# A change to a kernel

A Trainium2 kernel in raw Bass. Each change is traced through the code before it is run; then its result is given, and at the end why.

## The inputs

From the reference program:

~~~python
kernel_name = 'mk_vit_tower_cls_d2_tok_img1024_r4_274b4b'
~~~

The reference program's inputs, by name, type and shape:

~~~text
x: float32 [64, 3, 64, 64]
cls_tok: float32 [1, 1, 256]
L0_tok_W: float32 [768, 256]
L0_attn_Wr: float32 [256, 256]
L0_attn_Wk: float32 [256, 256]
L0_attn_Wv: float32 [256, 256]
L0_attn_Wo: float32 [256, 256]
L0_attn_r_mu: float32 [256]
L0_attn_k_mu: float32 [256]
L0_attn_v_mu: float32 [256]
L0_attn_w: float32 [256]
L0_attn_u: float32 [256]
L0_ffn_gate_w: float32 [1024, 256]
L0_ffn_up_w: float32 [1024, 256]
L0_ffn_down_w: float32 [256, 1024]
L0_ffn_s_in: float32 [1]
L0_ffn_s_in_down: float32 [1]
L1_attn_Wq: float32 [256, 1024]
L1_attn_Wk: float32 [256, 1024]
L1_attn_Wv: float32 [256, 1024]
L1_attn_Wo: float32 [1024, 256]
L1_attn_bo: float32 [256]
L1_ffn_gate_w: float32 [64, 256]
L1_ffn_gate_b: float32 [64]
L1_ffn_w1: float32 [64, 176, 256]
L1_ffn_w2: float32 [64, 256, 176]
L1_ffn_w3: float32 [64, 176, 256]
L1_ffn_ws1: float32 [352, 256]
L1_ffn_ws2: float32 [256, 352]
L1_ffn_ws3: float32 [352, 256]
~~~

## The kernel

This version passes the check below. Parts that the changes do not touch are left out, as marked.

~~~python
from contextlib import ExitStack
import concourse.bass as bass
from concourse import mybir
F32 = mybir.dt.float32
BF16 = mybir.dt.bfloat16
F32R = mybir.dt.float32r
I32 = mybir.dt.int32
U32 = mybir.dt.uint32
ALU = mybir.AluOpType
ACT = mybir.ActivationFunctionType
AX = mybir.AxisListType
RMAX = bass.bass_isa.ReduceOp.max
P = 128
B, T, D = 64, 17, 256
N = B * T
NT = -(-N // P)
DC = D // P
CH = 4
CW = N // CH
CB = B // CH
PF = 768 // P
# ... lines 22 to 29 left out
HPF = 6
# ... lines 31 to 33 left out
GW = 4 * T
SLOT = 32
E, TOPK, CAP = 64, 6, 128
EI = 176
# ... lines 38 to 44 stand in the diff
    a = ap.unsqueeze(axis)
    shape = list(a.shape)
    shape[axis] = n
    return a.broadcast_to(shape)
def need(eng, semaphore, count):
    if not (isinstance(count, int) and count <= 0):
# ... lines 51 to 66 stand in the diff
    def restart(self, at=0):
        self.at = at
    def cut(self, shape, dt=F32):
        n = 1
        for x in shape[1:]:
            n *= x
        words = n if dt != BF16 else -(-n // 2)
        a = self.tile[0:shape[0], self.at:self.at + words]
        self.at += words
        assert self.at <= self.words, (self.at, self.words)
        if dt != F32:
            a = a.bitcast(dt)[:, 0:n]
        if len(shape) == 3:
            a = a.rearrange("p (a b) -> p a b", a=shape[1])
        if len(shape) == 4:
            a = a.rearrange("p (a b c) -> p a b c", a=shape[1], b=shape[2])
        return a
def build(nc, A, out):
    with ExitStack() as ctx:
        def sem(name):
            return ctx.enter_context(nc.semaphore(name))
        def sems(name, n):
            return [sem(f"{name}{i}") for i in range(n)]
        def sb(name, shape, dt=F32):
            return ctx.enter_context(nc.sbuf_tensor(name, shape, dt))
        ps = ctx.enter_context(nc.psum_tensor("ps", [P, 8, 512], F32))
        h = sb("h", [P, NT, D])
        nTl = sb("nTl", [P, DC, N], F32R)
        xn = sb("xn", [P, NT, D])
        ident = sb("ident", [P, P])
# ... lines 97 to 106 left out
        gs6 = sb("gs6", [P, 5])
        gin = sb("gin", [P, 5])
        gil = sb("gil", [P, 5])
# ... lines 110 to 120 stand in the diff
        reg1 = Region(early.enter_context(nc.sbuf_tensor("region1", [P, R1W], F32)), R1W)
# ... lines 122 to 133 left out
        reg2 = Region(early.enter_context(nc.sbuf_tensor("region2", [P, R2W], F32)), R2W)
# ... lines 135 to 191 left out
        shared_w2 = reg1.cut([P, 3, D])
        gate_w = reg1.cut([P, DC, E])
        gate_at = reg1.at - DC * E
        gate_b = reg1.cut([P, E])
        w13_at = reg1.at
# ... lines 197 to 237 stand in the diff
            if at > spot[0]:
                sb("skip_" + name, [P, at - spot[0]])
            spot[0] = at + words
# ... lines 241 to 248 left out
        nTh = cuts(at_word(0, DC * N, "nTh"), 0, [DC, N])
# ... lines 250 to 254 left out
        gate_l = cuts(at_word(R1 + gate_at, DC * E, "gate_low"), 0, [DC, E])
# ... lines 256 to 259 left out
        wpair_h = [cuts(high, k * 3 * DC * P, [3, DC, P]) for k in range(2)]
# ... lines 261 to 268 stand in the diff
        s_cls = sem("s_cls")
        s_tokw = sem("s_tokw")
        s_patch = sems("s_patch", 3)
# ... lines 272 to 280 left out
        ln_low = {k: sem(f"ln_low{k}") for k in (2, 3)}
# ... lines 282 to 343 left out
        s_h3 = sem("s_h3")
        s_shi = sem("s_shi")
# ... lines 346 to 379 stand in the diff
        s_w1h = sem("s_w1h")
# ... lines 381 to 383 left out
        s_eh = sem("s_eh")
        s_ehtr = sem("s_ehtr")
# ... lines 386 to 397 stand in the diff
        def tiles(x, a, b):
            return x[:, a:b, :] if b < NT else x[0:rows(a), a, :]
        LN_PARTS = [(0, 6), (6, NT)]
        RKV = [(1, 0), (2, 0), (0, 0), (1, 1), (2, 1), (0, 1)]
        groups = [(0, 2), (2, 4), (4, 6), (6, 8), (8, 9)]
        @block.sync
        def _(sp):
# ... lines 405 to 418 left out
            sp.dma_start(rvec, A["rvec"]).then_inc(s_rw, 16)
# ... lines 420 to 427 stand in the diff
            sp.wait_ge(s_wT, 6)
# ... lines 429 to 440 left out
            for e in range(4):
                sp.dma_start(w13[e], A["moe_w13"][e]).then_inc(s_w13[e], 16)
                sp.dma_start(w2[e], A["moe_w2"][e]).then_inc(s_w2[e], 16)
            sp.dma_start(bo, A["bo"].partition_broadcast(P)).then_inc(s_bo, 16)
            for n in range(2, HP):
                sp.wait_ge(s_qk, 2 * (n - 2) + 1)
# ... lines 447 to 453 stand in the diff
                             A["moe_w13"][bass.ds(e, 1)].rearrange("e p c n -> p (e c) n")).then_inc(s_w13[m], 16)
            def load2(e, m):
# ... lines 456 to 464 stand in the diff
                for m in range(4):
                    load13(i + m, (2 + m) % 4)
                    load2(i + m - 2, m)
            for e in range(E - 2, E):
                load13(e, e % 4)
# ... lines 470 to 482 stand in the diff
            nc.gpsimd.memset(ident[:, :], 0.0).then_inc(s_const, 1)
# ... lines 484 to 487 left out
            nc.gpsimd.affine_select(out=ident[:, :], in_=ident[:, :], compare_op=ALU.not_equal, fill=1.0, base=0,
                                    pattern=[[-1, P]], channel_multiplier=1).then_inc(s_ident, 1)
# ... lines 490 to 497 left out
            def ln(k, part):
# ... lines 499 to 511 stand in the diff
                nc.gpsimd.partition_all_reduce(wmx_all[:, m:m + 1], wmx[:, m:m + 1], P, RMAX).then_inc(s_wmxa, 1)
# ... lines 513 to 603 left out
            def spread(n, j):
                pool.wait_ge(s_prT, n + 1)
                for q in range(4):
                    r = slice(SLOT * q, SLOT * q + SLOT)
                    nc.gpsimd.tensor_copy(pbd[j][r, :, q * T:(q + 1) * T], prT[r, :, 0:T]).then_inc(s_spread, 1)
                    pool.wait_ge(s_spread, 4 * n + q + 1)
            for n in range(HP):
                spread(n, n % 2)
# ... lines 612 to 652 stand in the diff
        def _(pe):
            def ln(k, lo=0, hi=len(groups)):
                pe.wait_ge(s_ident, 2)
                for g in range(lo, hi):
                    a, b = groups[g]
                    pe.wait_ge(ln_xn[k], b)
                    if g >= 2:
                        pe.wait_ge(ln_nT[k] if k < 2 else ln_low[k], g - 1)
                    for t in range(a, b):
                        for c in range(DC):
                            last = nc.tensor.transpose(
                                ps[:, g % 2, c * 256 + (t - a) * P:c * 256 + (t - a) * P + rows(t)],
                                xn[0:rows(t), t, c * P:(c + 1) * P], ident[0:rows(t), 0:rows(t)])
                    last.then_inc(ln_tr[k], 1)
            def product(out, parts_a, parts_b, first, last):
                nc.tensor.matmul(out, parts_a[0], parts_b[0], start=first, stop=False)
                nc.tensor.matmul(out, parts_a[0], parts_b[1], start=False, stop=False)
                return nc.tensor.matmul(out, parts_a[1], parts_b[0], start=False, stop=last)
# ... lines 671 to 846 left out
            for t in range(NT):
                if t < 4:
                    project(t, HP - 1, HP)
# ... lines 850 to 877 stand in the diff
                for u in range(2):
                    n = 2 * k + u
                    if n >= 4:
                        pe.wait_ge(s_sh_ev, n - 3)
                    for c in range(DC):
                        cs = slice(q * CW, (q + 1) * CW)
# ... lines 884 to 903 stand in the diff
                    need(pe, s_xbl, e - 1)
# ... lines 905 to 919 stand in the diff
                    need(pe, s_eh, n - 1)
# ... lines 921 to 932 left out
                if not known or 0 <= n - 2 < E:
# ... lines 934 to 936 left out
                    need(pe, s_yb, e - 1)
                    for c in range(2):
# ... lines 939 to 954 stand in the diff
# ... lines 955 to 960 left out
            def ln(k, lo=0, hi=len(groups)):
                for g in range(lo, hi):
                    a, b = groups[g]
                    act.wait_ge(ln_tr[k], g + 1)
                    w = (b - 1 - a) * P + rows(b - 1)
                    nc.scalar.activation((nT if k < 2 else nTh)[:, :, a * P:a * P + w],
                                         ps[:, g % 2, :].rearrange("p (c n) -> p c n", c=DC)[:, :, 0:w],
                                         ACT.Copy).then_inc(ln_nT[k], 1)
# ... lines 969 to 989 left out
            def decays(o):
                for j in range(2):
# ... lines 992 to 998 stand in the diff
                for q in range(CH):
                    act.wait_ge(s_rkv, n + 1)
                    src = ps[:, 2 + n % 6, 0:CW]
                    cs = slice(q * CW, (q + 1) * CW)
# ... lines 1003 to 1108 left out
            for n in range(HP + 1):
                if n + 1 < HP:
                    high_part(n + 1, (n + 1) % 2)
                if n == HP:
# ... lines 1113 to 1115 left out
                    nc.scalar.activation(gate_h, gate_w, ACT.Copy).then_inc(s_shi, 1)
                move(n, n % 2)
# ... lines 1118 to 1128 stand in the diff
                m = SIC[k // CH][1] - SIC[k // CH][0]
                if k >= 3:
                    act.wait_ge(s_hsh, k - 2)
# ... lines 1132 to 1146 stand in the diff
                    need(act, s_eh13, e - 1)
                    nc.scalar.activation(xbT_h[k % 2], ps[:, k % 2, 0:2 * P].rearrange("p (c n) -> p c n", c=DC),
                                         ACT.Copy).then_inc(s_xbT, 1)
                    act.wait_ge(s_w13[k], 4 * (e - k) + 16)
                    nc.scalar.activation(w13_h[k % 2], w13[k], ACT.Copy).then_inc(s_w1h, 1)
                if not known or 0 <= n - 1 < E:
                    e, k = n - 1, (m - 1) % 4
                    act.wait_ge(s_ehtr, e + 1)
                    need(act, s_y, e - 1)
                    nc.scalar.activation(ehT[k % 2], ps[0:EH, 4, 0:2 * P].rearrange("p (c n) -> p c n", c=2),
                                         ACT.Copy).then_inc(s_ehT, 1)
                if not known or 0 <= n < E:
                    act.wait_ge(s_eh13, n + 1)
                    need(act, s_eh, n - 1)
                    nc.scalar.activation(es[m % 2], ps[:, 2 + m % 2, 0:EI], ACT.Silu).then_inc(s_es, 1)
# ... lines 1162 to 1168 stand in the diff
        @block.vector
        def _(dve):
            chain = [0]
            def link(ins):
                chain[0] += 1
                ins.then_inc(s_dve, 1)
                dve.wait_ge(s_dve, chain[0])
# ... lines 1176 to 1230 left out
            def round_weight(m):
                dve.wait_ge(s_wdiv, m + 1)
                if m == 2:
# ... lines 1234 to 1240 stand in the diff
            link(V.reciprocal(gin[:, 3:5], gsc[:, 3:5]))
# ... lines 1242 to 1255 left out
            dve.wait_ge(s_tokmm, NT)
# ... lines 1257 to 1263 stand in the diff
                for c in range(DC):
                    dve.wait_ge(s_shift, 2 * i + c + 1)
                    V.scalar_tensor_tensor(out=mix[s][:, c, :], in0=nT[:, c, :], scalar=rvec[:, s, c:c + 1],
                                           in1=mix[s][:, c, :], op0=ALU.mult, op1=ALU.add).then_inc(s_mix, 1)
# ... lines 1268 to 1394 left out
            def softmax(n, j):
                for half in range(2):
                    dve.wait_ge(s_qk, 2 * n + half + 1)
                    for hd in range(2):
                        bias = alibi[:, 2 * n + hd, :] if isinstance(n, int) else \
                            alibi[:, bass.ds(2 * n + hd, 1), :].rearrange("p a b -> p (a b)")
                        for q in range(4):
                            r = slice(SLOT * q, SLOT * q + SLOT)
                            s0 = GT * hd + 8 * half
                            last = V.tensor_tensor(
# ... lines 1405 to 1438 left out
            for part, (a, b) in enumerate(LN_PARTS):
                for t in range(a, b):
# ... lines 1441 to 1443 left out
                    dve.wait_ge(s_h3, t + 1)
                    ln_stats(t)
                if part == 0:
                    ln_norm(3, 0)
# ... lines 1448 to 1459 stand in the diff
            link(V.tensor_tensor(prob, lg, bc(gsum, 2, E), ALU.mult))
            link(V.tensor_tensor(rank, prob, bc(gate_b, 1, NT), ALU.add))
# ... lines 1462 to 1507 stand in the diff
                    need(dve, s_eh13, e - 1)
                    V.tensor_tensor(xbT_l[k % 2], ps[:, k % 2, 0:2 * P].rearrange("p (c n) -> p c n", c=DC),
# ... lines 1510 to 1533 stand in the diff
    from concourse import mybir as mb
# ... lines 1535 to 1537 left out
    cols = np.zeros((768, 64, 17), np.float32)
# ... lines 1539 to 1555 left out
    table = np.where(i >= j, slope[:, None, None] * (i - j).astype(np.float32), np.float32(-1e30))
    lay |= {
# ... lines 1558 to 1560 left out
        "alibi": np.tile(table.astype(np.float32).transpose(1, 0, 2), (4, 1, 1)),
    }
    w13 = np.concatenate([g["L1_ffn_w1"], g["L1_ffn_w3"]], 1).transpose(0, 2, 1)
    lay |= {
        "moe_w13": w13.reshape(64, 2, 128, 352).transpose(0, 2, 1, 3),
        "moe_w2": g["L1_ffn_w2"].transpose(0, 2, 1).reshape(64, 2, 88, 256).transpose(0, 2, 1, 3),
        "shared_w": np.stack([g["L1_ffn_ws1"].T, g["L1_ffn_ws3"].T]),
# ... lines 1568 to 1573 stand in the diff
    A = {k: nc.dram_tensor(k, v.shape, mb.dt.from_np(v.dtype), kind="ExternalInput").ap() for k, v in lay.items()}
    out = nc.dram_tensor("out_0_dram", (1088, 256), mb.dt.float32, kind="ExternalOutput").ap()
# ... lines 1576 to 1578 left out
~~~

## The check

Each version is built for the chip and then run in the instruction-level simulator with its race detector on. The run must end, and the outputs must be finite and agree with the reference within bounds. A version can fail by a data race, a semaphore race, a deadlock, NaN or inf, wrong values, a read of memory that it has not written, or a refusal by the build. The simulator fills memory that was never written with NaN and refuses most reads of bytes that still belong to an earlier tile. The race detector takes semaphore waits and drains, with what follows from them, as order. Queue order serves between TensorE's matmuls and transposes, except in the row-tile case below; on another engine it does not order a compute instruction's write after an earlier compute instruction's read, whatever the distance. It also counts as data races, when nothing orders them, two engines on one PSUM bank and 32-partition quadrant, reads included; two matmuls from different row tiles of one tiling mode into one bank and quadrant; and two Pool instructions in which different Q7 cores both read or both write the same 16 partitions, the cores being counted from each operand's start partition. A wait on an engine's compute instruction covers its earlier compute instructions. Most reads of SBUF or PSUM bytes last written under another tensor's name are refused, padding included.

## Change 1, to the kernel above

~~~diff
--- before.py
+++ after.py
@@ -38,7 +38,11 @@
 EH = EI // 2
 SI = 2 * EI
 SIC = [(0, 128), (128, 256), (256, 352)]
-SKIP = 4096
+SKIP = 8192
+EB = 8
+SG = CAP // EB
+XW = D + E + E // 2
+G_MAGIC = 1.5 * 2.0 ** 23
 def rows(t):
     return min(P, N - t * P)
 def bc(ap, axis, n):
@@ -51,16 +55,16 @@
         eng.wait_ge(semaphore, count)
 def first_steps(step):
     for n in range(-4, -1):
-        step(n, n % 4)
+        step(n, n // EB, n % EB)
 def run_steps(eng, step):
-    lo, hi = 4, E - 4
+    lo, hi = EB, E - 2 * EB
     for n in range(-1, lo):
-        step(n, n % 4)
-    with eng.Fori(lo, hi - 3, 4) as i:
-        for m in range(4):
-            step(i + m, m)
+        step(n, n // EB, n % EB)
+    with eng.Fori(lo // EB, hi // EB, 1) as k:
+        for m in range(EB):
+            step(EB * k + m, k, m)
     for n in range(hi, E + 2):
-        step(n, n % 4)
+        step(n, n // EB, n % EB)
 class Region:
     def __init__(self, tile, words):
         self.tile, self.words, self.at = tile, words, 0
@@ -110,11 +114,9 @@
         alp = sb("alp", [P, 3])
         wmx = sb("wmx", [P, 3])
         wmx_all = sb("wmx_all", [P, 3])
-        slot1 = sb("slot1", [P, CAP, NT], BF16)
-        enum = sb("enum", [P, E])
-        before = sb("before", [P, P], BF16)
-        ones_bf = sb("ones_bf", [P, P], BF16)
-        tokid = sb("tokid", [P, NT, 2], BF16)
+        upto = sb("upto", [P, P + 512], BF16)
+        zrow = sb("zrow", [P, D])
+        lay8 = sb("lay8_sb", [P, EB + SG + 1])
         early = ExitStack()
         nT = early.enter_context(nc.sbuf_tensor("nT", [P, DC, N], F32))
         R1W = 11500
@@ -197,41 +199,41 @@
         w13 = [reg1.cut([P, DC, 2 * EI]) for _ in range(4)]
         w2 = [reg1.cut([EH, 2, D]) for _ in range(4)]
         reg2.restart()
-        lgT = reg2.cut([E, N])
         lg = reg2.cut([P, NT, E])
-        prob = reg2.cut([P, NT, E])
         rank = reg2.cut([P, NT, E])
         repl = reg2.cut([P, NT, E])
-        oneh = reg2.cut([P, NT, E])
-        sel = reg2.cut([P, NT, E])
         selb = reg2.cut([P, NT, E], BF16)
+        nth = reg2.cut([P, NT, E])
+        first = reg2.cut([P, NT, E])
         top8 = reg2.cut([P, NT, 8])
-        idx8 = reg2.cut([P, NT, 8]).bitcast(U32)
-        idx8f = reg2.cut([P, NT, 8])
         gmx = reg2.cut([P, NT])
         gsum = reg2.cut([P, NT])
-        place = reg2.cut([P, E, NT], BF16)
-        place32 = reg2.cut([P, NT, E])
-        prob3 = reg2.cut([P, E, NT, 3], BF16)
-        hsh = reg2.cut([P, 3, N])
+        xpk = reg2.cut([P, NT, XW - D])
         shg = [reg2.cut([P, CW]) for _ in range(3)]
         shu = [reg2.cut([P, CW]) for _ in range(3)]
-        onehot = [reg2.cut([P, CAP, NT], BF16) for _ in range(2)]
-        cols = [reg2.cut([P, NT, 5], BF16) for _ in range(2)]
-        slw = [reg2.cut([P, 1]) for _ in range(4)]
-        slf = [reg2.cut([P, 1]) for _ in range(4)]
+        group32 = reg2.cut([E, N])
+        assert reg2.at <= NT * TOPK * D
+        reg2.restart()
+        picked = reg2.cut([P, NT, TOPK * D])
+        hsh = reg2.cut([P, 3, N])
+        htile = reg2.cut([P, 3, P])
+        summed = xn
+        group = reg2.cut([E, N], BF16)
+        spread_e = reg2.cut([E, E, SG], BF16)
+        code = reg2.cut([P, N])
+        val = reg2.cut([P, N])
+        best8 = reg2.cut([P, EB])
+        fresh8 = reg2.cut([P, EB])
+        wide8 = reg2.cut([P, SG, EB])
+        slotf = reg2.cut([P, EB])
+        sloti = reg2.cut([P, EB]).bitcast(U32)
         sld = [reg2.cut([P, 1]).bitcast(U32) for _ in range(4)]
-        sli = [reg2.cut([P, 1]).bitcast(U32) for _ in range(4)]
-        xb = [reg2.cut([P, D]) for _ in range(4)]
+        xb = [reg2.cut([P, XW]) for _ in range(4)]
         es = [reg2.cut([P, EI]) for _ in range(2)]
         eh = [reg2.cut([P, EI]) for _ in range(2)]
         ehT = [reg2.cut([EH, 2, CAP]) for _ in range(2)]
         yb = [reg2.cut([P, D]) for _ in range(4)]
-        accs = [reg2.cut([P, NT, D]) for _ in range(2)]
         assert reg2.at <= high_at and 2 * DC * SI + DC * E <= 2 * 3 * DC * P
-        reg2.restart(PF * N + PF * D + D + NT * P + 4 * N)
-        zeros = reg2.cut([64, T * D])
-        reg2.restart()
         early.close()
         spot = [0]
         def at_word(at, words, name):
@@ -261,8 +263,8 @@
         shared_h = [cuts(high, k * DC * SI, [DC, SI]) for k in range(2)]
         gate_h = cuts(high, 2 * DC * SI, [DC, E])
         w13_h = [cuts(high, k * DC * 2 * EI, [DC, 2 * EI]) for k in range(2)]
-        x_rows = nc.dram_tensor("x_rows", (N, D), F32, kind="Internal").ap()
-        y_rows = [nc.dram_tensor(f"y_rows{j}", (N, D), F32, kind="Internal").ap() for j in range(2)]
+        x_rows = nc.dram_tensor("x_rows", (N, XW), F32, kind="Internal").ap()
+        y_rows = nc.dram_tensor("y_rows", (N * TOPK + 1, D), F32, kind="Internal").ap()
         s_const = sem("s_const")
         s_ident = sem("s_ident")
         s_dve = sem("s_dve")
@@ -346,34 +348,24 @@
         s_slo = sem("s_slo")
         s_mc = sem("s_mc")
         s_zeros = sem("s_zeros")
+        s_lay8 = sem("s_lay8")
         s_yzero = sem("s_yzero")
         s_moew = sem("s_moew")
         s_w13 = sems("s_w13", 4)
         s_w2 = sems("s_w2", 4)
         s_xrow = sem("s_xrow")
         s_lq = sem("s_lq")
-        s_lgT = sem("s_lgT")
-        s_logit = sem("s_logit")
         s_glg = sem("s_glg")
         s_gexp = sem("s_gexp")
         s_sel = sem("s_sel")
-        s_pos = sem("s_pos")
-        s_table = sem("s_table")
         s_sh = sem("s_sh")
         s_sh_ev = sem("s_sh_ev")
         s_hsh = sem("s_hsh")
         s_z = sem("s_z")
         s_h4 = sem("s_h4")
-        s_cols = sem("s_cols")
-        s_oneh = sem("s_oneh")
-        s_slots = sem("s_slots")
-        s_sldec = sem("s_sldec")
-        s_id = sem("s_id")
-        s_slf = sem("s_slf")
         s_sld = sem("s_sld")
         s_got = sems("s_got", 4)
         s_xbz = sem("s_xbz")
-        s_turn = sem("s_turn")
         s_xtb = sem("s_xtb")
         s_xbT = sem("s_xbT")
         s_xbl = sem("s_xbl")
@@ -386,12 +378,24 @@
         s_ehT = sem("s_ehT")
         s_y = sem("s_y")
         s_yb = sem("s_yb")
-        s_add = sems("s_add", 2)
-        s_hrow = sem("s_hrow")
+        s_add = sems("s_add", 4)
+        s_xpk = sem("s_xpk")
+        s_before = sem("s_before")
+        s_group = sem("s_group")
+        s_rep = sem("s_rep")
+        s_val = sem("s_val")
+        s_best = sem("s_best")
+        s_wide = sem("s_wide")
+        s_tabps = sem("s_tabps")
+        s_tab = sem("s_tab")
+        s_fresh = sem("s_fresh")
+        s_htile = sem("s_htile")
         s_back = sems("s_back", 3)
         s_fin = sem("s_fin")
         s_out = sem("s_out")
         block = ctx.enter_context(nc.Block())
+        def slot_of(table, e):
+            return table[:, e:e + 1] if isinstance(e, int) else table[:, bass.ds(e, 1)]
         CHUNKS = [(0, 4), (4, 8), (8, NT)]
         def token_rows(rows_, a, b):
             return rows_[a * P:b * P, :].rearrange("(t p) d -> p t d", p=P) if b < NT else rows_[a * P:N, :]
@@ -420,8 +424,9 @@
             for k in range(4):
                 sp.dma_start(rw[:, k, :].rearrange("p (c n) -> p c n", c=DC),
                              A["rwkv_w"][k].rearrange("(c p) n -> p c n", p=P)).then_inc(s_rw, 16)
+            sp.dma_start(lay8[:, :], A["lay8"]).then_inc(s_lay8, 16)
             sp.wait_ge(s_zeros, 1)
-            sp.dma_start(y_rows[1].rearrange("(p r) d -> p (r d)", p=64), zeros).then_inc(s_yzero, 16)
+            sp.dma_start(y_rows[1:, :].rearrange("(p r) d -> p r d", p=P), bc(zrow[:, :], 1, N * TOPK // P)).then_inc(s_yzero, 16)
             raw_weights(1)
             sp.wait_ge(s_wrnd, 1)
             raw_weights(2)
@@ -447,7 +452,7 @@
                 sp.dma_start(wpair[n % 2], A["wqkv"][n]).then_inc(s_wpair[n % 2], 16)
             for t in range(NT):
                 sp.wait_ge(ln_xn[3], t + 1)
-                sp.dma_start(x_rows[t * P:t * P + rows(t), :], xn[0:rows(t), t, :]).then_inc(s_xrow, 16)
+                sp.dma_start(x_rows[t * P:t * P + rows(t), 0:D], xn[0:rows(t), t, :]).then_inc(s_xrow, 16)
             def load13(e, m):
                 need(sp, s_eh13, e - 3)
                 sp.dma_start(w13[m], A["moe_w13"][e] if isinstance(e, int) else
@@ -456,9 +461,10 @@
                 need(sp, s_y, e - 3)
                 sp.dma_start(w2[m], A["moe_w2"][e] if isinstance(e, int) else
                              A["moe_w2"][bass.ds(e, 1)].rearrange("e p c n -> p (e c) n")).then_inc(s_w2[m], 16)
-            sp.wait_ge(s_h4, NT)
-            sp.dma_start(token_rows(y_rows[0], 0, NT - 1), h[:, 0:NT - 1, :]).then_inc(s_hrow, 16)
-            sp.dma_start(token_rows(y_rows[0], NT - 1, NT), h[0:64, NT - 1, :]).then_inc(s_hrow, 16)
+            sp.wait_ge(s_xpk, 1)
+            sp.dma_start(x_rows[0:(NT - 1) * P, D:XW].rearrange("(t p) d -> p t d", p=P),
+                         xpk[:, 0:NT - 1, :]).then_inc(s_xrow, 16)
+            sp.dma_start(x_rows[(NT - 1) * P:N, D:XW], xpk[0:rows(NT - 1), NT - 1, :]).then_inc(s_xrow, 16)
             load13(4, 0)
             load13(5, 1)
             with sp.Fori(6, E - 3, 4) as i:
@@ -470,13 +476,15 @@
                 load2(e - 2, (e - 2) % 4)
             for e in range(E - 2, E):
                 load2(e, e % 4)
-            for j in range(2):
-                sp.wait_ge(s_add[j], 16 * E // 2)
-                for c, (a, b) in enumerate(CHUNKS):
-                    sp.dma_start(tiles(accs[j], a, b), token_rows(y_rows[j], a, b)).then_inc(s_back[c], 16)
+            for j in range(4):
+                sp.wait_ge(s_add[j], 16 * E // 4)
+            for t in range(NT):
+                sp.dma_start(picked[0:rows(t), t, :],
+                             y_rows[1 + TOPK * P * t:1 + TOPK * (P * t + rows(t)), :].rearrange("(p k) d -> p (k d)", k=TOPK)
+                             ).then_inc(s_back[t // 4], 16)
             for c, (a, b) in enumerate(CHUNKS):
-                sp.wait_ge(s_fin, c + 1)
-                sp.dma_start(token_rows(out, a, b), tiles(accs[0], a, b)).then_inc(s_out, 16)
+                sp.wait_ge(s_fin, b)
+                sp.dma_start(token_rows(out, a, b), tiles(h, a, b)).then_inc(s_out, 16)
             sp.wait_ge(s_out, 48)
         @block.gpsimd
         def _(pool):
@@ -499,13 +507,12 @@
                 a, b = LN_PARTS[part]
                 pool.wait_ge(ln_pow, 2 * k + part + 1)
                 nc.gpsimd.tensor_tensor(rstd[:, a:b], veps[:, a:b], mhalf[:, a:b], ALU.pow).then_inc(ln_powed, 1)
-            nc.gpsimd.iota(slot1[:, :, :], [[1, CAP], [0, NT]], 1, 0, allow_small_or_imprecise_dtypes=True).then_inc(s_mc, 1)
-            nc.gpsimd.iota(enum[:, :], [[1, E]], 0, 0, allow_small_or_imprecise_dtypes=True).then_inc(s_mc, 1)
-            nc.gpsimd.iota(tokid[:, :, 0], [[0, NT]], 0, 1, allow_small_or_imprecise_dtypes=True).then_inc(s_mc, 1)
-            nc.gpsimd.iota(tokid[:, :, 1], [[P, NT]], -SKIP, 0, allow_small_or_imprecise_dtypes=True).then_inc(s_mc, 1)
-            nc.gpsimd.memset(ones_bf[:, :], 1.0).then_inc(s_mc, 1)
-            pool.wait_ge(s_mc, 5)
-            nc.gpsimd.affine_select(out=before[:, :], in_=ones_bf[:, :], compare_op=ALU.is_gt, fill=0.0, base=0,
+            nc.gpsimd.memset(upto[:, :], 0.125).then_inc(s_mc, 1)
+            pool.wait_ge(s_mc, 1)
+            nc.gpsimd.affine_select(out=upto[:, 0:P], in_=upto[:, 0:P], compare_op=ALU.is_gt, fill=0.0, base=0,
+                                    pattern=[[1, P]], channel_multiplier=-1).then_inc(s_mc, 1)
+            pool.wait_ge(s_mc, 2)
+            nc.gpsimd.affine_select(out=upto[:, 0:P], in_=upto[:, 0:P], compare_op=ALU.not_equal, fill=-256.0, base=0,
                                     pattern=[[1, P]], channel_multiplier=-1).then_inc(s_mc, 1)
             def largest(m):
                 pool.wait_ge(s_wmx, m + 1)
@@ -612,41 +619,46 @@
             ln(3, 0)
             ln(3, 1)
             pool.wait_ge(s_proj, NT)
+            nc.gpsimd.memset(first, 1.0).then_inc(s_xbz, 1)
             for j in range(4):
                 nc.gpsimd.memset(xb[j], 0.0).then_inc(s_xbz, 1)
-            for j in range(2):
-                nc.gpsimd.tensor_copy(cols[j][:, :, 0:2], tokid[:, :, :]).then_inc(s_xbz, 1)
+            pool.wait_ge(s_xbz, 5)
+            nc.gpsimd.memset(first[:, :, 0:1], 0.0).then_inc(s_xbz, 1)
+            nc.gpsimd.tensor_copy(spread_e, bc(ident[0:E, 0:E], 2, SG)).then_inc(s_xbz, 1)
+            nc.gpsimd.iota(code, [[-1, N]], SKIP, 0, allow_small_or_imprecise_dtypes=True).then_inc(s_xbz, 1)
+            pool.wait_ge(s_xbz, 8)
+            nc.gpsimd.memset(hsh[96:128, 2, :], 0.0).then_inc(s_xbz, 1)
+            pool.wait_ge(s_xbz, 9)
             for k in range(3 * CH):
                 ic, q = k // CH, k % CH
                 m = SIC[ic][1] - SIC[ic][0]
                 pool.wait_ge(s_sh_ev, 2 * k + 2)
                 nc.gpsimd.tensor_tensor(hsh[0:m, ic, q * CW:(q + 1) * CW], shg[k % 3][0:m, :], shu[k % 3][0:m, :],
                                         ALU.mult).then_inc(s_hsh, 1)
-            pool.wait_ge(s_xrow, 16 * NT)
-            pool.wait_ge(s_xbz, 6)
-            last_row = pool.to_reg(N - 1)
-            def gather(e, m):
-                pool.wait_ge(s_id, e + 1)
+            pool.wait_ge(s_xrow, 16 * (NT + 2))
+            pool.wait_ge(s_yzero, 16)
+            last_token = pool.to_reg(N - 1)
+            last_row = pool.to_reg(N * TOPK)
+            def gather(e, b, m8):
+                m = m8 % 4
+                pool.wait_ge(s_tab, 2 * b + 1 + m8 // 4)
                 need(pool, s_xtb, e - 3)
-                pool.sem_inc(s_turn, 1)
+                need(pool, s_sld, e - 3)
                 nc.gpsimd.indirect_dma_start(
-                    out=xb[m], out_offset=None, in_=x_rows, in_offset=bass.IndirectOffsetOnAxis(ap=sli[m], axis=0),
-                    bounds_check=last_row, oob_is_err=False).then_inc(s_got[m], 16)
-            def add(e, m):
+                    out=xb[m], out_offset=None, in_=x_rows, in_offset=bass.IndirectOffsetOnAxis(ap=sloti[:, m8:m8 + 1], axis=0),
+                    bounds_check=last_token, oob_is_err=False).then_inc(s_got[m], 16)
+            def put(e, m):
                 pool.wait_ge(s_yb, e + 1)
                 pool.wait_ge(s_sld, e + 1)
-                if isinstance(e, int) and e == 0:
-                    pool.wait_ge(s_hrow, 32)
-                need(pool, s_add[m % 2], 8 * (e - m % 2))
-                pool.sem_inc(s_turn, 1)
                 nc.gpsimd.indirect_dma_start(
-                    out=y_rows[m % 2], out_offset=bass.IndirectOffsetOnAxis(ap=sld[m], axis=0), in_=yb[m], in_offset=None,
-                    bounds_check=last_row, oob_is_err=False, compute_op=ALU.add).then_inc(s_add[m % 2], 16)
-            def pool_step(n, m):
+                    out=y_rows, out_offset=bass.IndirectOffsetOnAxis(ap=sld[m], axis=0), in_=yb[m], in_offset=None,
+                    bounds_check=last_row, oob_is_err=False).then_inc(s_add[m], 16)
+            def pool_step(n, b, m8):
+                m = m8 % 4
                 if not isinstance(n, int) or 0 <= n + 3 < E:
-                    gather(n + 3, (m + 3) % 4)
+                    gather(n + 3, b + (m8 + 3) // EB, (m8 + 3) % EB)
                 if not isinstance(n, int) or 0 <= n - 2 < E:
-                    add(n - 2, (m - 2) % 4)
+                    put(n - 2, (m - 2) % 4)
             first_steps(pool_step)
             run_steps(pool, pool_step)
         @block.tensor
@@ -850,28 +862,24 @@
                 else:
                     pe.wait_ge(s_h3, t - 3)
                     project(t, 0, HP)
-            for q in range(CH):
-                if q == 0:
-                    ln(3, 0, 3)
-                    pe.wait_ge(ln_low[3], 3)
-                    pe.wait_ge(s_slo, 1)
-                    pe.wait_ge(s_h3, 8)
-                if q == 2:
-                    ln(3, 3)
-                    pe.wait_ge(ln_low[3], len(groups))
-                if q >= 2:
-                    pe.wait_ge(s_lgT, q - 1)
-                cs = slice(q * CW, (q + 1) * CW)
-                for c in range(DC):
-                    mm = product(ps[0:E, 6 + q % 2, 0:CW], (gate_h[:, c, :], gate_l[:, c, :]),
-                                 (nTh[:, c, cs], nTl[:, c, cs]), c == 0, c == 1)
+            logits = ps[:, 4:6, :].rearrange("p a b -> p (a b)")
+            def gate_logits(lo, hi):
+                for t in range(lo, hi):
+                    if t == NT - 1:
+                        nc.tensor.matmul(logits[:, t * E:(t + 1) * E], nTh[:, 0, 0:P], gate_h[:, 0, :], start=True, stop=True)
+                    for c in range(DC):
+                        ts = slice(t * P, t * P + rows(t))
+                        mm = product(logits[0:rows(t), t * E:(t + 1) * E], (nTh[:, c, ts], nTl[:, c, ts]),
+                                     (gate_h[:, c, :], gate_l[:, c, :]), c == 0, c == 1)
                 mm.then_inc(s_lq, 1)
+            ln(3, 0, 3)
             pe.wait_ge(s_h3, NT)
-            pe.wait_ge(s_lgT, CH)
-            for t in range(NT):
-                mm = nc.tensor.transpose(ps[0:rows(t), 5 - t // 8, (t % 8) * E:(t % 8 + 1) * E],
-                                         lgT[:, t * P:t * P + rows(t)], ident[0:E, 0:E])
-            mm.then_inc(s_logit, 1)
+            pe.wait_ge(s_slo, 1)
+            pe.wait_ge(ln_low[3], 3)
+            gate_logits(0, 6)
+            ln(3, 3)
+            pe.wait_ge(ln_low[3], len(groups))
+            gate_logits(6, NT)
             def shared(k):
                 ic, q = k // CH, k % CH
                 a, b = SIC[ic]
@@ -884,20 +892,46 @@
                         mm = product(ps[0:b - a, n % 4, 0:CW], (shared_h[u][:, c, a:b], shared_l[u][:, c, a:b]),
                                      (nTh[:, c, cs], nTl[:, c, cs]), c == 0, c == 1)
                     mm.then_inc(s_sh, 1)
-            for k in range(8):
+            for k in range(6):
                 shared(k)
-            pe.wait_ge(s_mc, 6)
+            pe.wait_ge(s_mc, 3)
             pe.wait_ge(s_sel, 1)
-            for t in range(NT):
-                o = ps[:, 6 + t // 8, (t % 8) * E:(t % 8 + 1) * E]
-                for u in range(t):
-                    nc.tensor.matmul(o, ones_bf[:, :], selb[:, u, :], start=(u == 0), stop=False)
-                mm = nc.tensor.matmul(o, before[:, :], selb[:, t, :], start=(t == 0), stop=True)
-            mm.then_inc(s_pos, 1)
+            for a, b in ((0, 4), (4, 8), (8, NT)):
+                for u in range(b):
+                    at = max(u, a) * P
+                    w = min(b * P, N) - at
+                    mm = nc.tensor.matmul(ps[0:E, 5 + a // 4, at - a * P:at - a * P + w], selb[:, u, :],
+                                          upto[:, 0:w] if u >= a else upto[:, P:P + w], start=(u == 0), stop=(u == b - 1))
+            mm.then_inc(s_before, 1)
+            for k in range(6, 8):
+                shared(k)
+            def spread_groups(bank, q, c):
+                a, w = c * 512, min(512, N - c * 512)
+                e0 = EB * q
+                src = spread_e[:, e0:e0 + EB, :] if isinstance(q, int) else spread_e[:, bass.ds(e0, EB), :]
+                nc.tensor.matmul(ps[:, bank, 0:w], src.rearrange("p e g -> p (e g)"), group[:, a:a + w],
+                                 start=True, stop=True).then_inc(s_rep, 1)
+            def place_slots(q):
+                pe.wait_ge(s_wide, q + 1)
+                nc.tensor.matmul(ps[:, 6, 0:EB], wide8.rearrange("p g j -> p (g j)"), lay8[:, 0:EB],
+                                 start=True, stop=True).then_inc(s_tabps, 1)
+            pe.wait_ge(s_xbz, 8)
+            pe.wait_ge(s_group, 1)
+            for c in range(3):
+                spread_groups(5 + c, 0, c)
             for k in range(8, 3 * CH):
                 shared(k)
-            def pe_step(n, m):
-                known = isinstance(n, int)
+            pe.wait_ge(s_lay8, 16)
+            place_slots(0)
+            def second_shared(t):
+                w = rows(t) if isinstance(t, int) else P
+                pe.wait_ge(s_htile, t + 1)
+                for ic, (a, b) in enumerate(SIC):
+                    mm = nc.tensor.matmul(ps[0:w, 6, 0:D], htile[0:b - a, ic, 0:w], shared_w2[0:b - a, ic, :],
+                                          start=(ic == 0), stop=(ic == 2))
+                mm.then_inc(s_z, 1)
+            def pe_step(n, b, m8):
+                known, m = isinstance(n, int), m8 % 4
                 if not known or 0 <= n + 1 < E:
                     e, k = n + 1, (m + 1) % 4
                     pe.wait_ge(s_got[k], 4 * (e - k) + 16)
@@ -905,15 +939,22 @@
                     for c in range(DC):
                         mm = nc.tensor.transpose(ps[:, k % 2, c * P:(c + 1) * P], xb[k][:, c * P:(c + 1) * P], ident[:, :])
                     mm.then_inc(s_xtb, 1)
-                if not known or 0 <= n + 3 < E:
-                    e, k = n + 3, (m + 3) % 4
-                    pe.wait_ge(s_oneh, e + 1)
-                    pe.wait_ge(s_cols, e + 1)
-                    need(pe, s_sldec, e)
-                    for t in range(NT):
-                        mm = nc.tensor.matmul(ps[:, 6, 0:5], onehot[k % 2][:, :, t], cols[k % 2][:, t, :],
-                                              start=(t == 0), stop=(t == NT - 1))
-                    mm.then_inc(s_slots, 1)
+                if m8 >= 5 and (not known or n < E - 2 * EB):
+                    q, c = b + 2, m8 - 5
+                    if c:
+                        pe.wait_ge(s_val, 3 * q + c - 2)
+                    else:
+                        pe.wait_ge(s_fresh, q)
+                        need(pe, s_h4, b + 1)
+                    spread_groups(6, q, c)
+                if m8 == 2 and (not known or n < E - EB):
+                    place_slots(b + 1)
+                if m8 == 4 and (not known or n >= 0):
+                    pe.wait_ge(s_fresh, b + 2 if not known else min(b + 2, E // EB))
+                    second_shared(b)
+                if known and n == E - 2:
+                    pe.wait_ge(s_h4, NT - 1)
+                    second_shared(NT - 1)
                 if not known or 0 <= n < E:
                     pe.wait_ge(s_xbl, n + 1)
                     pe.wait_ge(s_w1l, n + 1)
@@ -939,16 +980,7 @@
                         mm = nc.tensor.matmul(ps[:, 5 + 2 * (k % 2), 0:D], ehT[k % 2][:, c, :], w2[k][:, c, :],
                                               start=(c == 0), stop=(c == 1))
                     mm.then_inc(s_y, 1)
-            pe.wait_ge(s_table, 1)
             first_steps(pe_step)
-            pe.wait_ge(s_hsh, 3 * CH)
-            for t in range(NT):
-                pe.wait_ge(s_sh_ev, 24) if t < 4 else pe.wait_ge(s_h4, t - 3)
-                for ic, (a, b) in enumerate(SIC):
-                    mm = nc.tensor.matmul(ps[0:rows(t), t % 4, 0:D], hsh[0:b - a, ic, t * P:t * P + rows(t)],
-                                          shared_w2[0:b - a, ic, :], start=(ic == 0), stop=(ic == 2))
-                mm.then_inc(s_z, 1)
-            pe.wait_ge(s_h4, NT)
             run_steps(pe, pe_step)
         @block.scalar
         def _(act):
@@ -992,7 +1024,6 @@
                     nc.scalar.activation(d0[:, j, :], msk.rearrange("p b t -> p (b t)"), ACT.Copy,
                                          scale=edec[:, j, o:o + 1]).then_inc(s_d0, 1)
             decays(0)
-            act.wait_ge(s_yzero, 16)
             act.wait_ge(s_scanz, 1)
             n = 0
             for s, o in RKV:
@@ -1118,11 +1149,7 @@
             norm(3, 0)
             ln(3, 0, 3)
             norm(3, 1)
-            for q in range(CH):
-                if q == 2:
-                    ln(3, 3)
-                act.wait_ge(s_lq, q + 1)
-                nc.scalar.activation(lgT[:, q * CW:(q + 1) * CW], ps[0:E, 6 + q % 2, 0:CW], ACT.Copy).then_inc(s_lgT, 1)
+            ln(3, 3)
             act.wait_ge(s_glg, 1)
             nc.scalar.activation(lg, lg, ACT.Exp).then_inc(s_gexp, 1)
             for k in range(3 * CH):
@@ -1132,15 +1159,17 @@
                 for u, (dst, func) in enumerate(((shg, ACT.Silu), (shu, ACT.Copy))):
                     act.wait_ge(s_sh, 2 * k + u + 1)
                     nc.scalar.activation(dst[k % 3][0:m, :], ps[0:m, (2 * k + u) % 4, 0:CW], func).then_inc(s_sh_ev, 1)
-            act.wait_ge(s_table, 1)
-            act.wait_ge(s_xbz, 6)
-            def act_step(n, m):
-                known = isinstance(n, int)
-                if not known or 0 <= n + 4 < E:
-                    e, k = n + 4, m
-                    need(act, s_slots, e - 1)
-                    src = prob3[:, e, :, :] if known else prob3[:, bass.ds(e, 1), :, :].rearrange("p e t k -> p (e t) k")
-                    nc.scalar.activation(cols[k % 2][:, :, 2:5], src, ACT.Copy).then_inc(s_cols, 1)
+            def act_step(n, b, m8):
+                known, m = isinstance(n, int), m8 % 4
+                if m8 == 3 and (not known or n >= 0) or known and n == E - 3:
+                    t = b if m8 == 3 else NT - 1
+                    if known and t == 0:
+                        act.wait_ge(s_hsh, 3 * CH)
+                        act.wait_ge(s_xbz, 9)
+                    need(act, s_z, t)
+                    w = rows(t) if isinstance(t, int) else P
+                    nc.scalar.activation(htile[:, :, 0:w], hsh[:, :, t * P:t * P + w] if isinstance(t, int) else
+                                         hsh[:, :, bass.ds(t * P, P)], ACT.Copy).then_inc(s_htile, 1)
                 if not known or 0 <= n + 1 < E:
                     e, k = n + 1, (m + 1) % 4
                     act.wait_ge(s_xtb, e + 1)
@@ -1162,7 +1191,7 @@
                 if not known or 0 <= n - 2 < E:
                     e, k = n - 2, (m - 2) % 4
                     act.wait_ge(s_y, e + 1)
-                    need(act, s_add[k % 2], 8 * (e - 4 - k % 2) + 16)
+                    need(act, s_add[k], 4 * (e - 4 - k) + 16)
                     nc.scalar.activation(yb[k], ps[:, 5 + 2 * (k % 2), 0:D], ACT.Copy).then_inc(s_yb, 1)
             first_steps(act_step)
             run_steps(act, act_step)
@@ -1234,7 +1263,7 @@
                     dve.wait_ge(s_wtr, 2)
                 round_fp4(wraw[m % 2], wtmp, (wq4, wq4b)[m % 2]).then_inc(s_wrnd, 1)
             dve.wait_ge(s_const, 4)
-            V.memset(zeros, 0.0).then_inc(s_zeros, 1)
+            V.memset(zrow[:, :], 0.0).then_inc(s_zeros, 1)
             V.memset(xn[:, NT - 1, :], 0.0)
             V.memset(h[64:128, NT - 1, :], 0.0)
             dve.wait_ge(s_gs, 16)
@@ -1257,7 +1286,6 @@
             for s in range(3):
                 V.memset(mix[s].rearrange("p c (b t) -> p (c b) t", t=T)[:, :, 0:1], 0.0).then_inc(s_mixz, 1)
             link(V.memset(dA[:, :, 0:2], 0.0))
-            dve.wait_ge(s_yzero, 16)
             V.memset(dB.rearrange("p c (b t) -> p (c b) t", t=T)[:, :, 0:2], 0.0).then_inc(s_scanz, 1)
             dve.wait_ge(s_mixz, 3)
             for i, s in enumerate((1, 2, 0)):
@@ -1448,12 +1476,11 @@
             ln_norm(3, 1)
             low_parts(3, 0, 3)
             low_parts(3, 3, len(groups))
-            link(V.memset(lg[64:128, NT - 1, :], 0.0))
-            dve.wait_ge(s_logit, 1)
-            link(V.tensor_copy(lg[0:64, NT - 1, :], ps[0:64, 4, 0:E]))
-            link(V.tensor_copy(lg[:, 0:8, :].rearrange("p t e -> p (t e)"), ps[:, 5, :]))
-            link(V.tensor_reduce(gmx, lg, AX.X, ALU.max))
-            V.tensor_tensor(lg, lg, bc(gmx, 2, E), ALU.subtract).then_inc(s_glg, 1)
+            dve.wait_ge(s_lq, 2)
+            logits = ps[:, 4:6, :].rearrange("p a b -> p (a b)")[:, 0:NT * E].rearrange("p (t e) -> p t e", e=E)
+            prob, nth16 = xpk[:, :, 0:E], xpk.bitcast(BF16)[:, :, 2 * E:3 * E]
+            link(V.tensor_reduce(gmx, logits, AX.X, ALU.max))
+            V.tensor_tensor(lg, logits, bc(gmx, 2, E), ALU.subtract).then_inc(s_glg, 1)
             dve.wait_ge(s_gexp, 1)
             link(V.tensor_reduce(gsum, lg, AX.X, ALU.add))
             link(V.reciprocal(gsum, gsum))
@@ -1462,46 +1489,49 @@
             for t in range(NT):
                 ins = V.max(top8[:, t, :], rank[:, t, :])
             link(ins)
+            link(V.memset(top8[:, :, TOPK:8], -3e38))
             for t in range(NT):
-                V.max_index(idx8[:, t, :], top8[:, t, :], rank[:, t, :])
                 ins = V.match_replace(repl[:, t, :], top8[:, t, :], rank[:, t, :], -1e30)
             link(ins)
-            link(V.tensor_copy(idx8f, idx8))
-            link(V.tensor_scalar(sel, repl, -1e29, None, ALU.is_lt))
-            dve.wait_ge(s_mc, 6)
-            for k in (TOPK, TOPK + 1):
-                link(V.tensor_tensor(oneh, bc(enum[:, :], 1, NT), bc(idx8f[:, :, k], 2, E), ALU.is_equal))
-                link(V.tensor_tensor(sel, sel, oneh, ALU.subtract))
-            link(V.memset(sel[64:128, NT - 1, :], 0.0))
-            V.tensor_copy(selb, sel).then_inc(s_sel, 1)
-            parts = prob3.rearrange("p e t k -> p t e k")
-            link(V.tensor_copy(parts[:, :, :, 0], prob))
-            link(V.tensor_tensor(oneh, prob, parts[:, :, :, 0], ALU.subtract))
-            link(V.tensor_copy(parts[:, :, :, 1], oneh))
-            link(V.tensor_tensor(parts[:, :, :, 2], oneh, parts[:, :, :, 1], ALU.subtract))
-            dve.wait_ge(s_pos, 1)
-            link(V.scalar_tensor_tensor(out=place32[:, NT - 1, :], in0=ps[:, 7, 0:E], scalar=1.0, in1=sel[:, NT - 1, :],
-                                        op0=ALU.add, op1=ALU.mult))
-            link(V.scalar_tensor_tensor(out=place32[:, 0:8, :], in0=ps[:, 6, :].rearrange("p (t e) -> p t e", t=8),
-                                        scalar=1.0, in1=sel[:, 0:8, :], op0=ALU.add, op1=ALU.mult))
-            V.tensor_scalar(place, place32.rearrange("p t e -> p e t"), float(2 * CAP - 1), None,
-                            ALU.min).then_inc(s_table, 1)
-            dve.wait_ge(s_table, 1)
-            def dve_step(n, m):
-                known = isinstance(n, int)
-                if not known or 0 <= n + 3 < E:
-                    e, k = n + 3, (m + 3) % 4
-                    dve.wait_ge(s_slots, e + 1)
-                    V.tensor_reduce(slf[k], ps[:, 6, 0:2], AX.X, ALU.add).then_inc(s_slf, 1)
-                    need(dve, s_eh, e - 3)
-                    V.tensor_reduce(slw[k], ps[:, 6, 2:5], AX.X, ALU.add).then_inc(s_sldec, 1)
-                    dve.wait_ge(s_slf, e + 1)
-                    V.tensor_scalar(sli[k], slf[k], float(SKIP), None, ALU.add).then_inc(s_id, 1)
-                if not known or 0 <= n + 4 < E:
-                    e, k = n + 4, m
-                    need(dve, s_slots, e - 1)
-                    row = place[:, e, :] if known else place[:, bass.ds(e, 1), :].rearrange("p e t -> p (e t)")
-                    V.tensor_tensor(onehot[k % 2], slot1[:, :, :], bc(row, 1, CAP), ALU.is_equal).then_inc(s_oneh, 1)
+            link(V.tensor_scalar(selb, repl, -1e29, None, ALU.is_lt))
+            V.memset(selb[64:128, NT - 1, :], 0.0).then_inc(s_sel, 1)
+            dve.wait_ge(s_sel, 1)
+            dve.wait_ge(s_xbz, 8)
+            link(V.tensor_tensor_scan(nth.rearrange("p t e -> p (t e)"), first.rearrange("p t e -> p (t e)"),
+                                      selb.rearrange("p t e -> p (t e)"), 0.0, ALU.mult, ALU.add))
+            V.tensor_copy(nth16, nth).then_inc(s_xpk, 1)
+            dve.wait_ge(s_before, 1)
+            link(V.tensor_scalar(group32, ps[0:E, 5:8, :].rearrange("p a b -> p (a b)")[:, 0:N], 256.0 - 0.4375, G_MAGIC,
+                                 ALU.add, ALU.add))
+            V.tensor_scalar(group, group32, G_MAGIC, None, ALU.subtract).then_inc(s_group, 1)
+            dve.wait_ge(s_lay8, 16)
+            def mask_groups(src, a, w):
+                V.scalar_tensor_tensor(out=val[:, a:a + w], in0=src, scalar=lay8[:, EB + SG:EB + SG + 1], in1=code[:, a:a + w],
+                                       op0=ALU.is_equal, op1=ALU.mult).then_inc(s_val, 1)
+            def best_slots(q):
+                dve.wait_ge(s_val, 3 * q + 1)
+                V.max(best8, val).then_inc(s_best, 1)
+            def widen_slots(q):
+                dve.wait_ge(s_best, q + 1)
+                need(dve, s_tabps, q)
+                V.tensor_tensor(wide8, bc(best8, 1, SG), bc(lay8[:, EB:EB + SG], 2, EB), ALU.mult).then_inc(s_wide, 1)
+            def keep_slots(q, half):
+                if half == 0:
+                    dve.wait_ge(s_tabps, q + 1)
+                    V.tensor_copy(fresh8, ps[:, 6, 0:EB]).then_inc(s_fresh, 1)
+                    dve.wait_ge(s_fresh, q + 1)
+                a, b = 4 * half, 4 * half + 4
+                need(dve, s_sld, 8 * q + 4 * half - 4)
+                V.tensor_scalar(slotf[:, a:b], fresh8[:, a:b], -1.0, float(SKIP), ALU.mult, ALU.add)
+                V.tensor_scalar(sloti[:, a:b], fresh8[:, a:b], -1.0, float(SKIP), ALU.mult, ALU.add).then_inc(s_tab, 1)
+            dve.wait_ge(s_rep, 3)
+            mask_groups(ps[:, 5:8, :].rearrange("p a b -> p (a b)")[:, 0:N], 0, N)
+            best_slots(0)
+            widen_slots(0)
+            keep_slots(0, 0)
+            keep_slots(0, 1)
+            def dve_step(n, b, m8):
+                known, m = isinstance(n, int), m8 % 4
                 if not known or 0 <= n + 1 < E:
                     e, k = n + 1, (m + 1) % 4
                     dve.wait_ge(s_xbT, e + 1)
@@ -1510,24 +1540,41 @@
                                     xbT_h[k % 2].bitcast(F32), ALU.subtract).then_inc(s_xbl, 1)
                     dve.wait_ge(s_w1h, e + 1)
                     V.tensor_tensor(w13_l[k], w13[k], w13_h[k % 2].bitcast(F32), ALU.subtract).then_inc(s_w1l, 1)
+                if m8 in (6, 7) and (not known or n < E - 2 * EB) or m8 == 0 and (not known or n < E - EB):
+                    q, c = (b + 2, m8 - 6) if m8 else (b + 1, 2)
+                    a, w = c * 512, min(512, N - c * 512)
+                    dve.wait_ge(s_rep, 3 * q + c + 1)
+                    mask_groups(ps[:, 6, 0:w], a, w)
+                    if c == 2:
+                        best_slots(q)
+                if m8 == 1 and (not known or n < E - EB):
+                    widen_slots(b + 1)
+                if m8 == 4 and (not known or n >= 0) or known and n == E - 2:
+                    t = b if m8 == 4 else NT - 1
+                    r = slice(0, rows(t) if isinstance(t, int) else P)
+                    dst = h[r, t, :] if isinstance(t, int) else h[r, bass.ds(t, 1), :].rearrange("p a d -> p (a d)")
+                    dve.wait_ge(s_z, t + 1)
+                    V.tensor_tensor(dst, ps[r, 6, 0:D], dst, ALU.add).then_inc(s_h4, 1)
                 if not known or 0 <= n < E:
                     dve.wait_ge(s_es, n + 1)
-                    dve.wait_ge(s_sldec, n + 1)
+                    dve.wait_ge(s_got[m], 4 * (n - m) + 16)
                     need(dve, s_ehtr, n - 1)
-                    V.scalar_tensor_tensor(out=eh[m % 2], in0=es[m % 2], scalar=slw[m], in1=ps[:, 2 + m % 2, EI:2 * EI],
-                                           op0=ALU.mult, op1=ALU.mult).then_inc(s_eh, 1)
-                    need(dve, s_add[m % 2], 8 * (n - 4 - m % 2) + 16)
-                    V.tensor_copy(sld[m], sli[m]).then_inc(s_sld, 1)
+                    V.scalar_tensor_tensor(out=eh[m % 2], in0=es[m % 2], scalar=slot_of(xb[m], D + n),
+                                           in1=ps[:, 2 + m % 2, EI:2 * EI], op0=ALU.mult, op1=ALU.mult).then_inc(s_eh, 1)
+                    need(dve, s_add[m], 4 * (n - 4 - m) + 16)
+                    dve.wait_ge(s_tab, 2 * b + 1 + m8 // 4)
+                    V.scalar_tensor_tensor(out=sld[m], in0=slotf[:, m8:m8 + 1], scalar=float(TOPK),
+                                           in1=slot_of(xb[m].bitcast(BF16), 2 * (D + E) + n), op0=ALU.mult,
+                                           op1=ALU.add).then_inc(s_sld, 1)
+                if m8 in (3, 7) and (not known or 0 <= n < E - EB):
+                    keep_slots(b + 1, m8 // 4)
             first_steps(dve_step)
+            run_steps(dve, dve_step)
             for t in range(NT):
-                dve.wait_ge(s_z, t + 1)
-                V.tensor_tensor(h[0:rows(t), t, :], ps[0:rows(t), t % 4, 0:D], h[0:rows(t), t, :],
-                                ALU.add).then_inc(s_h4, 1)
-            run_steps(dve, dve_step)
-            for c, (a, b) in enumerate(CHUNKS):
-                dve.wait_ge(s_back[c], 32)
-                V.tensor_tensor(tiles(accs[0], a, b), tiles(accs[0], a, b), tiles(accs[1], a, b), ALU.add
-                                ).then_inc(s_fin, 1)
+                r = slice(0, rows(t))
+                dve.wait_ge(s_back[t // 4], 16 * min(4, NT - t // 4 * 4))
+                link(V.tensor_reduce(summed[r, t, :], picked[r, t, :].rearrange("p (k d) -> p d k", k=TOPK), AX.X, ALU.add))
+                V.tensor_tensor(h[r, t, :], h[r, t, :], summed[r, t, :], ALU.add).then_inc(s_fin, 1)
 def kernel(**inputs):
     import numpy as np
     import concourse.bacc as bacc
@@ -1568,6 +1615,8 @@
         "shared_w2": g["L1_ffn_ws2"].T,
         "moe_gate": g["L1_ffn_gate_w"].T,
         "moe_gate_b": g["L1_ffn_gate_b"],
+        "lay8": np.concatenate([np.repeat(np.eye(8), 16, 0), np.tile(np.eye(16), (8, 1)),
+                                np.tile(np.arange(16.0), 8)[:, None]], 1).astype(np.float32),
     }
     lay = {k: np.ascontiguousarray(v) for k, v in lay.items()}
     nc = bacc.Bacc("TRN2", target_bir_lowering=False, num_devices=1)
~~~

### Trace

1. The diff in order.
   - SKIP becomes 8192; EB=8, SG=16, XW=352. Steps run as (n, n//8, n%8), with Fori over k=1..5.
   - `upto`, `zrow` and `lay8` are added. Region 2 is re-cut, with `picked` aliasing the routing scratch.
   - `x_rows` is now 352 wide and `y_rows` is one tensor of 6529 rows. Semaphores change.
   - SP: zero fill, packed probabilities and final `picked` loads.
   - Pool: masks, `first`, `code`, `spread_e`, gather and put.
   - PE: gate logits in banks 4-5, prefix counts and the first spread in 5-7, the later spreads, place and second_shared in bank 6.
   - Act: `htile`. DVE: selection, tables, final reduction.

2. Space. The scratch cuts reach about 6842 words, below 9·6·256=13824. The second cuts run 13824 + hsh 3264 + htile 384 + group 544 + spread_e 512 + code and val 2176 + small 164 + xb 1408 + es/eh 704 + ehT 512 + yb 1024 = 24516. The old total was about 20776. `high_at` is defined in omitted lines, so the assert cannot be decided.

3. Gate logits. Tiles 0-7 fill bank 4 (8·64=512) and tile 8 goes in bank 5. Are rows 64-127 of tile 8 unwritten when DVE reads all 128? The extra matmul with `nTh[:, 0, 0:P]` writes them. The Trainium skill says `first_mm` clears bits, not data, so finished neighbours survive. DVE waits for `s_lq` 2.

4. Selection. `top8[:, :, 6:8]` becomes -3e38, so match_replace marks six entries. `selb` rows 64+ of tile 8 are zeroed. The scan with `first`=0 at e=0 gives `nth` 1..6. DVE waits for `s_xbz` 8: first, four xb, first column, spread_e, code. That is exactly eight, and the ninth follows only after a wait on 8.

5. Prefix. `upto` is 0.125 above the diagonal, -256 on it, 0 below, and 0.125 beyond column 128. For chunk (0,4), u=3 writes columns 384..511 with `upto[:,0:128]`. For chunk (8,9), w=64. u=0 covers the full chunk with start, so its bits are set and later u add. A selected token gives pos/8-256; adding 255.5625 leaves pos/8-0.4375, which rounds to floor(pos/8). An unselected token gives at least 256. BF16 rounding there never reaches 0..15, and positions of 128 and up map to 16 or more and drop, as the capacity asks.

6. Table. `lay8` has 8+16+1=25 columns, and column 24 is p%16. Partition e·16+g holds the codes 8192-token of group g; max returns its eight earliest tokens. `wide8` times the repeated eye(8) gives out[(g j), e]=best8[e·16+g, j]. Empty slots give code 0, hence id 8192, beyond 1087: the gather skips them. Is 6·8192+nth also skipped by put? 49152 exceeds 6528, so yes. Stale xb rows are finite, since xb was zeroed first.

7. Destination rows. 6·token+nth spans 1..6528. SP zeroes `y_rows[1:]`, 128·51 rows, and Pool waits for `s_yzero` 16. `picked` reads from 1+768t, k innermost by token, which matches. Puts of different experts are no longer serialized, but (token, nth) pairs are distinct and there is no accumulate, so no live row repeats.

8. Bank 6 schedule. At n=-3 (b=-1, m8=5) q=1, c=0 waits for `s_fresh` 1. At n=-2, c=1 waits for `s_val` 2, and at n=-1, c=2 waits for 3. DVE masks at n=-2,-1,0 wait for `s_rep` 4,5,6, then max waits for `s_val` 4. widen(1) is at n=1, place(1) at n=2 on `s_wide` 2, and the fresh8 copy at n=3 on `s_tabps` 2. second_shared(0) at n=4 waits for `s_fresh` 2; DVE adds h there; the next spread at n=5 needs `s_h4` 1. No two engines overlap on the bank. In the loop k=5 makes q=7. At n=48 the c=2 mask of q=7 runs, and at n=50 place(7). At n=60 min(9,8)=8. At n=62 tile 8 waits for `s_h4` 8.

9. Does a cycle arise? In step m8=6, PE waits for DVE's mask c=0. That follows DVE's `s_xbT` wait, which needs only PE's transpose issued earlier in that step. gather(8) at n=5 waits for `s_tab` 3, made at DVE n=3. gather(12) at n=9 waits for 4, made at n=7. Neither closes a cycle.

10. Table reuse. keep_slots(b+1,0) waits for `s_sld` 8b+4, which covers the slotf reads 0..3. DVE has by then waited on `s_got` for experts 8b..8b+3, so sloti columns 0..3 are free. Half 1 needs 8b+8. Is `fresh8` rewritten while the earlier half-1 read is unordered? `s_tabps` follows `s_wide` of a later DVE instruction, which covers it. best8 is covered by `s_val`, val by `s_fresh`, and wide8 by `s_tabps`.

11. xb reuse. gather(e) waits for `s_xtb` e-3 and `s_sld` e-3, covering PE's transpose and DVE's weight and nth reads of e-4. Columns D+n and 640+n in bf16 hold the probability and nth. `s_add[m]` reaches 4·(n-4-m)+16 before sld or yb is reused.

12. Removed PE wait `s_sh_ev` 24: are banks 0-3 still being read at the first xb transpose? Pool waits for `s_sh_ev` 24 in its product loop before gathering, and PE waits for `s_got`, so evacuation is ordered. The removed `s_yzero` waits guarded the zeros alias, now replaced by standalone `zrow`.

13. hsh and htile. ic=2 fills 96 rows and the memset fills 96-127. Act waits for `s_hsh` 12 and `s_xbz` 9; htile rewrites wait for `s_z`. Pool's early writes into region 2 come after ln(3,1), hence after all h3 statistics; older readers lie in omitted lines.

14. End. `s_add` reaches 16·16=256 each. `s_back` waits are 64, 64 and 16. `s_fin` reaches 4, 8, 9. Writes to `summed` (xn) follow the x_rows DMAs through `s_xrow` and the gathers.

15. No printed fault was found. The riskiest new access is the shared use of bank 6, closed by `need(pe, s_h4, b + 1)` and the `s_fresh` waits. What remains open is the unseen `high_at` and how the detector views unordered scatters into one `y_rows`. The forecast is a pass.

Verdict before the run: it passes the check (chance of passing: 76 in 100).

### Result

The version passed the check.

## Why change 1 passed

A near version failed with a data race:

~~~text
RaceCondition: Single-core race (core 0)
WRITE(region2) without proper synchronization with prior op READ(region2) which is DVE instruction #691, but this WRITE is only synchronized with DVE instructions through #689.
Prior Instruction I-6372 : DVE TensorScalarPtr wait:S[s_tab]>=2 out=[dt.uint32@region2_set+20867:[[28000, 128], [1, 1]]] in=[dt.float32@region2_set+20855:[[28000, 128], [1, 1]], 6, dt.bfloat16@region2_set+44495:[[56000, 128], [1, 1]]] op0=AluOpType.mult reverse0=False op1=AluOpType.add reverse1=False apply_transpose=False is_tensor_scalar_addr=False is_scalar_tensor_tensor=True is_tensor_tensor_scan=False negate_second_output=False  update:S[s_sld]++1
[cut]
~~~

From that version to this one:

~~~diff
--- before.py
+++ after.py
@@ -1522,4 +1522,5 @@
                     dve.wait_ge(s_fresh, q + 1)
                 a, b = 4 * half, 4 * half + 4
+                need(dve, s_sld, 8 * q + 4 * half - 4)
                 V.tensor_scalar(slotf[:, a:b], fresh8[:, a:b], -1.0, float(SKIP), ALU.mult, ALU.add)
                 V.tensor_scalar(sloti[:, a:b], fresh8[:, a:b], -1.0, float(SKIP), ALU.mult, ALU.add).then_inc(s_tab, 1)
~~~

The easiest place to break was the reuse of `slotf` on the Vector engine. In a step with `m8 == 7`, the instruction writing `sld[m]` reads `slotf[:, m8:m8 + 1]`. The next one in program order, `keep_slots(b + 1, 1)`, rewrites `slotf[:, a:b]` with a=4, b=8.

The check's rule decides it: outside TensorE, queue order does not order a compute instruction's write after an earlier compute instruction's read. `need(dve, s_sld, 8 * q + 4 * half - 4)` supplies the order. For q=1, half=1 it waits for 8, the count reached by expert 7's own `s_sld` increment. For half=0 it waits for 4, which covers experts 0 to 3.

The near version lacks only this line. Its message gives I-6372 as the earlier read, with `wait:S[s_tab]>=2`. The region 2 cuts put `slotf` at word 20848, so 20855 is column 7. The output at 20867 is `sld[3]`, and 44495 in bf16 is `xb[3]` at 640+7. The read is therefore expert 7's. The message does not print the write; it is likely the `slotf` write of `keep_slots(1, 1)`, synchronized only through #689 while the read is #691. Harm from the missing wait on a chip was not run.

The trace in hindsight. The forecast was right. Step 10 decided it: it gives the waits 8b+4 and 8b+8 for the two halves and ties the first to `slotf` reads 0..3. Recounted, both are right, as are the 24516 words of step 2 and the `s_rep`, `s_val` and `s_fresh` values of step 8.



Step 15 ranked bank 6 as the riskiest, while the near version failed at `slotf`, which step 10 had closed. Step 2's doubt about `high_at` and step 15's about unordered scatters are settled for the build and the detector. Step 13 left older readers of region 2 to omitted lines; the run reported none.

To carry over. When a raw Bass change refills a small table on the Vector engine in the same step that reads it, find the semaphore wait that covers the last read of each column, or an explicit drain, since this check does not take queue order for a write after a read.
